# A change to a kernel

A Trainium2 kernel in raw Bass. Each change is traced through the code before it is run; then its result is given, and at the end why.

## The inputs

From the reference program:

~~~python
kernel_name = 'mk_decoder_postln_d2_seqx_r8_6c9b68'
~~~

The reference program's inputs, by name, type and shape:

~~~text
x: float32 [64, 128, 128]
fside_BxSxS_0: float32 [64, 128, 128]
ctx_1024: float32 [64, 120, 128]
L0_attn_wq: float32 [128, 1024]
L0_attn_wk: float32 [128, 1024]
L0_attn_wv: float32 [128, 1024]
L0_attn_wo: float32 [1024, 128]
L0_attn_q_norm_w: float32 [1024]
L0_attn_k_norm_w: float32 [1024]
L0_xattn_Wq: float32 [128, 128]
L0_xattn_bq: float32 [128]
L0_xattn_Wk: float32 [128, 128]
L0_xattn_bk: float32 [128]
L0_xattn_Wv: float32 [128, 128]
L0_xattn_bv: float32 [128]
L0_xattn_Wp: float32 [128, 128]
L0_xattn_bp: float32 [128]
L0_ffn_gate_w: float32 [128, 8]
L0_ffn_ew1: float32 [8, 128, 256]
L0_ffn_ew2: float32 [8, 128, 256]
L0_ffn_ew3: float32 [8, 256, 128]
L0_ffn_sw1: float32 [128, 256]
L0_ffn_sw2: float32 [128, 256]
L0_ffn_sw3: float32 [256, 128]
L1_attn_w_qkv: float32 [128, 384]
L1_attn_w_out: float32 [128, 128]
L1_xattn_Wq: float32 [128, 512]
L1_xattn_Wk: float32 [128, 512]
L1_xattn_Wv: float32 [128, 512]
L1_xattn_Wo: float32 [512, 128]
L1_xattn_bo: float32 [128]
L1_ffn_w_gate: float32 [512, 128]
L1_ffn_w_up: float32 [512, 128]
L1_ffn_w_down: float32 [128, 512]
~~~

## The kernel

This version passes the check below. Parts that the changes do not touch are left out, as marked.

~~~python
from contextlib import ExitStack
import numpy as np
import concourse.bass as bass
from concourse import mybir
F32 = mybir.dt.float32
BF16 = mybir.dt.bfloat16
U32 = mybir.dt.uint32
ALU = mybir.AluOpType
ACT = mybir.ActivationFunctionType
AX = mybir.AxisListType
P = 128
CTX = 120
WH = 8
NH = 16
HD = P // NH
EXPERTS = 8
# ... lines 17 to 26 left out
        self.slot, self.ring, self.count = r % ring, ring, count
# ... lines 28 to 37 left out
    def done(self, per=1, part=None):
        return self.p * (self.ring * per) + (self.slot * per + (per if part is None else part))
    def landed(self):
        return self.p * 16 + 16
def need(eng, sem, value):
    if not isinstance(value, int) or value > 0:
        eng.wait_ge(sem, value)
def looped(at):
    return not isinstance(at.p, int)
def keep_awake(pe, bank, weights, moving, times):
    for _ in range(times):
        pe.matmul(bank, weights, moving, start=True, stop=True)
# ... lines 50 to 57 left out
class Core:
# ... lines 59 to 62 left out
    def sb(self, name, shape, dtype=F32, ctx=None):
        count = int(np.prod(shape[1:]))
        if ctx is None or count >= 64 or dtype == U32:
            return (ctx or self.ctx).enter_context(self.nc.sbuf_tensor(name, shape, dtype))
        part = self.small[:, self.taken:self.taken + count]
        self.taken += count
        return part if len(shape) == 2 else part.rearrange("p (a b) -> p a b", a=shape[1])
# ... lines 70 to 75 left out
    def passed(self, last=False):
# ... lines 77 to 84 left out
def allocate(K):
    K.SS = K.ctx.enter_context(K.nc.psum_tensor("psS", [P, 2048], F32))
    K.S = [K.SS[:, 0:1024], K.SS[:, 1024:2048]]
    K.T = K.ctx.enter_context(K.nc.psum_tensor("psT", [P, 1024], F32))
    K.W = [K.T[:, 0:512], K.T[:, 512:1024]] + [K.ctx.enter_context(K.nc.psum_tensor(f"psW{i}", [P, 512], F32))[:] for i in (2, 3)]
    K.pr = [K.sb(f"pr{i}", [P, 1024]) for i in range(4)]
    K.ident = K.sb("ident", [P, P])
    K.identb = K.sb("identb", [P, P], BF16)
    K.alibi = K.sb("alibi", [P, WH * 48])
    K.causal = K.sb("causal", [P, 4 * P], BF16)
    K.quadmask = K.sb("quadmask", [P, 4])
    K.rope = K.sb("rope", [P, 4 * P])
    K.unround = K.sb("unround", [P, 1])
    K.emptied = K.ctx.enter_context(K.nc.semaphore("emptied"))
    K.zeros = K.sb("zeros", [P, 2, P])
    K.blank = K.sb("blank", [P, BLANKS, ROW])
    K.half = K.sb("half", [P, 2])
    K.eps = K.sb("eps", [P, 1])
    K.Mself = K.sb("Mself", [P, WH * P])
    K.Nself = K.sb("Nself", [P, WH * P])
    K.Gram = K.sb("Gram", [P, 2 * P])
    K.wide = K.sb("wide", [P, 3, 4 * P])
    K.wideo = K.sb("wideo", [P, 4, P])
    K.xw = K.sb("xw", [P, 4, P])
    K.xb = K.sb("xb", [P, 2])
    K.rowb = K.sb("rowb", [P, 3, P])
    K.rw = K.sb("rw", [P, 6, P])
    K.gate = K.sb("gate", [P, EXPERTS])
    K.e1 = K.sb("e1", [P, EXPERTS + 1, HID])
    K.e2 = K.sb("e2", [P, EXPERTS + 1, HID])
    K.e3 = K.sb("e3", [P, EXPERTS + 1, 2, P])
    K.tg = K.sb("tg", [P, INNER], BF16)
    K.tu = K.sb("tu", [P, INNER], BF16)
    K.td = K.sb("td", [P, 4, P], BF16)
    K.tmean = K.sb("tmean", [P, 3])
    K.tstep = K.sb("tstep", [P, 3])
def set_up(K, D):
    nc = K.nc
    with ExitStack() as ctx:
# ... lines 124 to 127 left out
        qk = K.sb("qk", [P, WH], F32, ctx)
# ... lines 129 to 132 left out
        banks = [K.S[0][:, 0:512], K.S[0][:, 512:1024], K.S[1][:, 0:512], K.S[1][:, 512:1024]] + K.W
        cols = lambda j: slice(j * P, (j + 1) * P)
        with nc.Block() as block:
            @block.sync
            def _(sp):
                sp.dma_start(wT[:, 0, :], D["t_wq"]).then_inc(w_in[0], 16)
                sp.dma_start(wT[:, 1, :], D["t_wk"]).then_inc(w_in[1], 16)
                for n, name in enumerate(("L0_attn_q_norm_w", "L0_attn_k_norm_w")):
                    sp.dma_start(qkw[:, n, :], D[name].rearrange("(h e) -> e h", e=P),
                                 allow_slow_non_contiguous=True).then_inc(norms_in, 16)
                sp.dma_start(K.ident[:], D["c_ident"]).then_inc(norms_in, 16)
# ... lines 144 to 160 left out
            def _(dve):
                dve.wait_ge(norms_in, 48)
                dve.tensor_copy(K.identb[:], K.ident[:])
                dve.tensor_tensor(qk[:], qkw[:, 0, :], qkw[:, 1, :], ALU.mult).then_inc(made, 1)
                dve.wait_ge(w_in[0], 16)
                dve.wait_ge(made, 1)
                for h in range(WH):
                    dve.tensor_scalar(wTs[:, cols(h)], wT[:, 0, cols(h)], qk[:, h:h + 1], None, ALU.mult).then_inc(made, 1)
# ... lines 169 to 217 left out
def attend_window(K, D, tag, x_dram, out_dram, nseq):
    nc = K.nc
    ring = 4
    GROUPS, KEYS, PLACE = 4, 48, 64
# ... lines 222 to 229 left out
    K.taken = 0
    with ExitStack() as ctx:
        def sb(name, shape, dtype=F32):
            return K.sb(tag + name, shape, dtype, ctx)
# ... lines 234 to 245 left out
        pr = K.pr
        nmax = [sb(f"nmax{i}", [P, WH]) for i in range(2)]
        tot = [sb(f"tot{i}", [P, WH]) for i in range(ring)]
        inv = [sb(f"inv{i}", [P, WH]) for i in range(ring)]
        pT = [sb(f"pT{i}", [P, 4 * P]) for i in range(2)]
# ... lines 251 to 263 left out
        S_ps, Y_ps, pT_ps, out_ps = sem("S_ps"), sem("Y_ps"), sem("pT_ps"), sem("out_ps")
        xM_sb, Y_sb, exped = sem("xM_sb"), sem("Y_sb"), sem("exped")
        sT_sb, pT_sb, squared, scaled = sem("sT_sb"), sem("pT_sb"), sem("squared"), sem("scaled")
        biased, maxed, inverted, summed = sem("biased"), sem("maxed"), sem("inverted"), sem("summed")
# ... lines 268 to 275 left out
        heads = lambda t: t[:, 0:WH * PLACE].rearrange("p (h k) -> p h k", k=PLACE)[:, :, 0:KEYS]
        group = lambda g: slice(32 * g, 32 * g + 32)
        with nc.Block() as block:
            @block.sync
            def _(sp):
                def step(c):
# ... lines 282 to 293 left out
                    if c.live and not looped(c):
                        for dst, src in late[3 * c.n:3 * c.n + 3] if c.n < 12 else ():
                            sp.dma_start(dst, src, allow_slow_non_contiguous=True).then_inc(late_in, 16)
# ... lines 297 to 299 left out
                    if l.live:
# ... lines 301 to 303 left out
                        own = x_dram[l.n].rearrange("(g k) d -> k g d", k=32)
                        for at in (0, PLACE):
                            sp.dma_start(near[l.slot][at + BEFORE:at + KEYS, :, :], own).then_inc(near_in[l.slot], 16)
                            sp.dma_start(near[l.slot][at:at + BEFORE, 1:GROUPS, :],
                                         own[32 - BEFORE:32, 0:GROUPS - 1, :]).then_inc(near_in[l.slot], 16)
                pipeline(sp, step, ring, nseq, *span)
                for dst, src in late[36:]:
                    sp.dma_start(dst, src, allow_slow_non_contiguous=True).then_inc(late_in, 16)
# ... lines 312 to 317 left out
            def _(pe):
                pe.wait_ge(cleared, CLEARED)
                def step(c):
# ... lines 321 to 344 left out
                    if b.live:
# ... lines 346 to 348 left out
                        for h in range(WH):
                            for i in range(GROUPS):
# ... lines 351 to 354 left out
                                if h == WH - 1:
                                    last.then_inc(S_ps, 1)
# ... lines 357 to 366 left out
                    if g.live:
                        need(pe, scaled, g.done())
                        pe.transpose(inputs[:, P:2 * P], xs[g.slot % 2][:], K.ident[:]).then_inc(sT_ps, 1)
                    if t.live:
# ... lines 371 to 373 left out
                        for i in range(GROUPS):
                            for k in range(2):
                                rows = slice(PLACE * k, PLACE * k + KEYS)
# ... lines 377 to 385 left out
            def _(act):
# ... lines 387 to 396 left out
                def exps(e, some):
                    if e.live:
# ... lines 399 to 404 left out
                        if some[-1] == WH - 1:
                            last.then_inc(exped, 1)
# ... lines 407 to 417 left out
            def _(dve):
                for i in range(ring):
                    dve.memset(sT[i][:, 0:BEFORE], 0.0).then_inc(cleared, 1)
                    dve.memset(pr[i][:, 0:WH * PLACE].rearrange("p (h k) -> p h k", k=PLACE)[:, :, KEYS:], 0.0).then_inc(cleared, 1)
                    for at in (0, PLACE):
                        dve.memset(near[i][at:at + BEFORE, 0, :], 0.0).then_inc(cleared, 1)
                def step(c):
# ... lines 425 to 427 left out
                    if t.live:
                        need(dve, Y_ps, (t - 2).done(2))
                        need(dve, pT_ps, t.done())
                        dve.tensor_copy(pT[t.slot % 2][:], turns[:]).then_inc(pT_sb, 1)
# ... lines 432 to 463 left out
                    if b.live:
                        need(dve, biased, b.done())
                        need(dve, exped, (b - 2).done())
                        dve.tensor_reduce(nmax[b.slot % 2][:], heads(pr[b.slot]), AX.X, ALU.max, negate=True).then_inc(maxed, 1)
# ... lines 468 to 508 left out
def attend_pairs(K, D, tag, x_dram, out_dram, nseq):
    nc = K.nc
    ring = 4
    J, DH = 4, 64
# ... lines 513 to 519 left out
    K.taken = 0
    with ExitStack() as ctx:
        def sb(name, shape, dtype=F32):
            return K.sb(tag + name, shape, dtype, ctx)
# ... lines 524 to 531 left out
        pr = K.pr
        nmax = [sb(f"nmax{i}", [P, WH]) for i in range(2)]
        tot = [sb(f"tot{i}", [P, WH]) for i in range(ring)]
        inv = [sb(f"inv{i}", [P, WH]) for i in range(ring)]
        pT = [sb(f"pT{i}", [P, WH * P]) for i in range(2)]
# ... lines 537 to 563 left out
        in_ps, proj_ps, S_ps, pT_ps, O_ps, V_ps, out_ps = (sem(n) for n in (
# ... lines 565 to 569 left out
        exped, tanhed, maxed, inverted, weighed = (sem(n) for n in (
# ... lines 571 to 579 left out
        cols = lambda j: slice(j * P, (j + 1) * P)
        rows = lambda half: slice(DH * half, DH * half + DH)
        def place(j, half):
            return (4 * half + j) * P
        with nc.Block() as block:
# ... lines 585 to 604 left out
            def _(pe):
                keep_awake(pe, W3, K.ident[:], K.wide[:, 0, :], 2)
                def step(c):
# ... lines 608 to 637 left out
                    if b.live:
                        need(pe, qk_sb, b.done(2))
                        need(pe, exped, (b - 1).done(2))
                        for j in range(J):
                            for half in range(2):
# ... lines 643 to 645 left out
                                if j == J - 1:
                                    last.then_inc(S_ps, 1)
# ... lines 648 to 672 left out
                    if a.live:
                        need(pe, x_in[a.slot], a.landed())
                        pe.transpose(W2[:, 0:P], x[a.slot][:], K.ident[:]).then_inc(in_ps, 1)
                    if n.live:
                        need(pe, xround, n.done(XR))
                        pe.transpose(W2[:, turned_x], xr[n.slot % 2][:], K.ident[:]).then_inc(xqT_ps, 1)
# ... lines 679 to 696 left out
            def _(act):
                def exps(b, places):
# ... lines 699 to 704 left out
                    for i in places:
                        last = act.activation(pr[b.slot][:, i * P:i * P + CTX], S0[:, i * P:i * P + CTX], ACT.Exp,
                                              bias=nmax[b.slot % 2][:, i:i + 1], accum_out=tot[b.slot][:, i:i + 1])
                        if i % 4 == 3:
                            last.then_inc(exped, 1)
                def step(c):
                    a, m, b, t, n, f, r = c + 3, c + 1, c, c - 3, c - 4, c - 5, c - 6
                    if t.live:
                        need(act, pT_ps, t.done(2))
                        need(act, O_ps, (t - 2).done(2))
                        act.copy(pT[t.slot % 2][0:CTX, inner:], W1[0:CTX, :]).then_inc(pT_sb[1], 1)
# ... lines 716 to 745 left out
            def _(dve):
                def step(c):
# ... lines 748 to 792 left out
                    if t.live:
                        need(dve, O_ps, (t - 2).done(2))
                        need(dve, pT_ps, t.done(2, 1))
                        dve.tensor_copy(pT[t.slot % 2][0:CTX, 0:inner], W0[0:CTX, :]).then_inc(pT_sb[0], 1)
# ... lines 797 to 800 left out
                    if n.live:
# ... lines 802 to 806 left out
                        dve.tensor_reduce(g[:, 0:1], xo[n.slot][:], AX.X, ALU.max, apply_absolute_value=True).then_inc(xround, 1)
# ... lines 808 to 815 left out
                    if b.live:
                        need(dve, S_ps, b.done(2))
                        need(dve, exped, (b - 2).done(2))
                        dve.tensor_reduce(nmax[b.slot % 2][:], S0[:].rearrange("p (h k) -> p h k", h=WH)[:, :, 0:CTX],
                                          AX.X, ALU.max, negate=True).then_inc(maxed, 1)
# ... lines 821 to 834 left out
                    if f.live:
                        need(dve, zround, f.done(ZR, 3))
                        dve.tensor_reduce(s[:, 1:2], z[:], AX.X, ALU.max, apply_absolute_value=True).then_inc(zround, 1)
                pipeline(dve, step, ring, nseq, *span)
            @block.gpsimd
            def _(pool):
                K.clear(pool)
                def weigh(w, half):
                    for i in range(4 * half, 4 * half + 4):
                        last = pool.tensor_scalar(pr[w.slot][:, i * P:i * P + CTX], pr[w.slot][:, i * P:i * P + CTX],
# ... lines 845 to 880 left out
def attend_narrow(K, D, tag, x_dram, out_dram, nseq):
    nc = K.nc
    units, G, J = 2, 4, 4
    part_rows = K.results[0:3 * nseq * P, :].rearrange("(i p a) d -> i p a d", p=P, a=3)
    ring, uring, ucount = 4, 4 * units, nseq * units
# ... lines 886 to 892 stand in the diff
        return looped(x) or 0 <= x.n < nseq + 2 + behind
    with ExitStack() as ctx:
        def sb(name, shape, dtype=F32):
            return K.sb(tag + name, shape, dtype, ctx)
# ... lines 897 to 908 left out
        qk = [sb(f"qk{i}", [P, 2 * P]) for i in range(ring)]
        spun = [sb(f"spun{i}", [P, 2, 2 * P]) for i in range(2)]
        Qm = [sb(f"Qm{i}", [P, J * P]) for i in range(2)]
        Vx = [sb(f"Vx{i}", [P, NH * 32 + 32]) for i in range(ring)]
        pr = K.pr
        nmax = [sb(f"nmax{i}", [P, 8]) for i in range(4)]
# ... lines 915 to 919 left out
        pT = [sb(f"pT{i}", [P, 1024]) for i in range(2)]
# ... lines 921 to 933 left out
        shared_ps, proj_ps, S_ps, pT_ps, O_ps, inv_ps = (sem(n) for n in (
            "shared_ps", "proj_ps", "S_ps", "pT_ps", "O_ps", "inv_ps"))
        shared_sb, invT_sb, oT_sb = (sem(n) for n in ("shared_sb", "invT_sb", "oT_sb"))
        pT_sb = [sem("pT_sb0"), sem("pT_sb1")]
        exped, halves, spun_sb, maxed, inverted, spread = (sem(n) for n in (
            "exped", "halves", "spun_sb", "maxed", "inverted", "spread"))
        summed, counted, meaned, normed = (sem(n) for n in ("summed", "counted", "meaned", "normed"))
        cleared, masked, eased, lnroot = sem("cleared"), sem("masked"), sem("eased"), sem("lnroot")
        W = K.W
        span = (-4 * units, 2 * ring * units, (nseq - 3) // ring * ring * units, (nseq + behind + 2) * units)
        wq, wk, wv, wout = (K.rw[:, n, :] for n in (0, 1, 2, 5))
        rows = lambda g: slice(32 * g, 32 * g + 32)
        with nc.Block() as block:
# ... lines 947 to 967 left out
            def _(pe):
                keep_awake(pe, W[3][:], K.ident[:], K.wide[:, 0, :], 8)
                pe.wait_ge(cleared, ring)
                def turn_sums(r):
                    if r.live and r.slot % units == units - 1:
                        k = item(r)
                        need(pe, spread, k.done())
                        pe.transpose(W[3][:, P:2 * P], invx[k.slot % 2][:], K.ident[:]).then_inc(inv_ps, 1)
                def turn_half(t, half):
                    if t.live:
                        need(pe, exped, t.done(2, half + 1))
                        need(pe, pT_sb[half], (t - 1).done())
                        for n in range(4):
                            last = pe.transpose(W[half][:, n * P:(n + 1) * P],
                                                pr[t.slot % 4][:, (4 * half + n) * P:(4 * half + n + 1) * P], K.ident[:])
                        last.then_inc(pT_ps, 1)
                def step(u):
                    t, j, i = u - 2, u.slot % units, item(u)
                    b, a = i + 1, i + 2
                    turn_half(t, 0)
                    if j == 0 and b.live:
                        need(pe, shared_sb, b.done())
                        for n, w in enumerate((wq, wk, K.rw[:, 3, :], K.rw[:, 4, :])):
                            last = pe.matmul(W[2][:, n * P:(n + 1) * P], w, xT[b.slot][:], start=True, stop=True)
                        last.then_inc(proj_ps, 1)
                    if j == units - 1 and bank(a):
# ... lines 994 to 1003 left out
                            last = pe.matmul(W[2][:, P:2 * P], xT[b.slot][:], wv, start=True, stop=True)
                        if a.live:
                            need(pe, pnormed, a.done())
                            last = pe.transpose(W[2][:, 2 * P:3 * P], x[a.slot][:], K.ident[:])
                        last.then_inc(shared_ps, 1)
# ... lines 1009 to 1028 stand in the diff
                        need(pe, pT_sb[1], t.done())
                        need(pe, oT_sb, (k - 1).done())
# ... lines 1031 to 1037 stand in the diff
                keep_awake(pe, K.S[0][:, 0:512], K.ident[:], K.wide[:, 0, :], 5)
            @block.scalar
            def _(act):
                def step(u):
                    e, t = u - 1, u - 2
                    if e.live:
                        need(act, maxed, e.done())
# ... lines 1045 to 1047 left out
                    for n, (g, m) in enumerate(heads((u.slot - 1) % units)):
                        if t.live and n == 4:
                            need(act, O_ps, (t - 2).done(J))
                            need(act, pT_ps, t.done(2))
                            act.copy(pT[t.slot % 2][:, 512:1024], W[1][:]).then_inc(pT_sb[1], 1)
# ... lines 1053 to 1059 stand in the diff
                pipeline(act, step, uring, ucount, *span)
            @block.vector
            def _(dve):
                for i in range(ring):
                    dve.memset(Vx[i][:], 0.0).then_inc(cleared, 1)
                dve.wait_ge(cleared, ring)
                def step(u):
                    t, j, i = u - 2, u.slot % units, item(u)
                    b, a = i + 1, i + 2
                    if t.live:
                        need(dve, O_ps, (t - 2).done(J))
                        need(dve, pT_ps, t.done(2, 1))
                        dve.tensor_copy(pT[t.slot % 2][:, 0:512], W[0][:]).then_inc(pT_sb[0], 1)
                        if j == units - 1:
                            k = item(t)
                            need(dve, exped, t.done(2))
# ... lines 1076 to 1084 left out
                    if r.live and r.slot % units == units - 1:
# ... lines 1086 to 1092 left out
                    if j == units - 1 and bank(a):
# ... lines 1094 to 1101 left out
                        if b.live:
                            need(dve, O_ps, (b - 4).done(units * J))
                            dve.tensor_copy(Vx[b.slot][:].rearrange("p (g r) -> p g r", g=G)[:, :, 0:P].rearrange(
                                "p g (m a) -> p g m a", a=32)[:, :, :, 0:HD],
                                W[2][:, P:2 * P].rearrange("p (g m d) -> p g m d", g=G, m=J))
# ... lines 1107 to 1114 left out
                    q = i + 3
                    if q.live and j == 0:
                        need(dve, pjoined, q.done())
                        dve.bn_stats(pstats[q.slot % 2][:], whole[q.slot % 2][:]).then_inc(pcounted, 1)
# ... lines 1119 to 1128 stand in the diff
            @block.gpsimd
            def _(pool):
                K.clear(pool)
                def step(u):
                    j, i = u.slot % units, item(u)
                    b, q, l, k, o = i + 1, i + 3, i + 4, i + (-1), i + (-behind)
# ... lines 1135 to 1145 stand in the diff
                                               ALU.mult).then_inc(masked, 1)
                        return
                    s, z = q.slot % 2, o.slot % 2
                    if k.live:
                        need(pool, inverted, k.done())
                        need(pool, inv_ps, (k - 2).done())
                        pool.tensor_tensor(invx[k.slot % 2][:].rearrange("p (h d) -> p h d", h=NH),
                                           inv[k.slot % 2][:].rearrange("p (h a) -> p h a", a=1).to_broadcast([P, NH, HD]),
# ... lines 1154 to 1190 left out
def attend_keys_major(K, D, tag, x_dram, routed, nseq):
    nc = K.nc
    ring = 4
    G, J, R = 4, 4, 4
    gain = HD ** -0.5
    sizes = (CTX, P)
    places = (slice(0, CTX), slice(CTX, CTX + P))
    S = [K.SS[:, 512 * i:512 * i + 512] for i in range(3)]
    T = [K.T[:, 0:512], K.T[:, 512:1024], K.SS[:, 1536:2048]]
    turn = (0, 1, 2, 0, 1, 2, 0, 1)
    before = (6, 7, 5, 0, 1, 2, 3, 4)
    W0, W1 = K.W[2], K.W[3]
    K.taken = 0
    with ExitStack() as ctx:
        def sb(name, shape, dtype=F32):
            return K.sb(tag + name, shape, dtype, ctx)
# ... lines 1207 to 1213 left out
        Qm = [sb(f"Qm{i}", [P, J * P]) for i in range(ring)]
        Vx = [sb(f"Vx{i}", [P, 2, G, P]) for i in range(ring)]
        PT = K.pr
        nmax = [sb(f"nmax{i}", [P, G * J]) for i in range(2)]
# ... lines 1218 to 1241 left out
        in_ps, proj_ps, S_ps, nb_ps, T_ps, ctx_ps, O_ps, Ot_ps, oT_ps, y_ps = (sem(n) for n in (
            "in_ps", "proj_ps", "S_ps", "nb_ps", "T_ps", "ctx_ps", "O_ps", "Ot_ps", "oT_ps", "y_ps"))
        in_sb, qk_sb, v_sb, nb_sb, exped, O_sb, oT_sb = (sem(n) for n in (
            "in_sb", "qk_sb", "v_sb", "nb_sb", "exped", "O_sb", "oT_sb"))
        cleared, ready, masked, put_ctx, split, maxed = (sem(n) for n in (
# ... lines 1247 to 1254 left out
        rows = lambda g: slice(32 * g, 32 * g + 32)
# ... lines 1256 to 1270 left out
        with nc.Block() as block:
# ... lines 1272 to 1301 left out
            def _(pe):
# ... lines 1303 to 1305 left out
                def scores(c, r):
# ... lines 1307 to 1325 left out
                    for n in range(2):
# ... lines 1327 to 1333 left out
                        if c.live:
                            pe.matmul(to[:, 256:256 + CTX + P], Qm[c.slot][rows(g), P * j0 + P:P * j0 + 2 * P],
                                      xf[c.slot][rows(g), every], start=True, stop=True).then_inc(S_ps, 1)
                def weigh(t, ck):
# ... lines 1338 to 1345 left out
                    for j in range(J):
                        for g in range(G):
                            cols = slice(0, P) if j < 3 else slice(P, 2 * P)
# ... lines 1349 to 1353 left out
                def step(c):
# ... lines 1355 to 1372 left out
                    if a.live:
                        need(pe, x_in[a.slot], a.p * 32 + 32)
                        pe.transpose(W0[:, 0:P], x[a.slot][:], K.ident[:]).then_inc(in_ps, 1)
# ... lines 1376 to 1385 left out
                    if n.live:
                        need(pe, scaled, n.done(2))
                        pe.transpose(W0[:, 384:512], O[n.slot % 2][:], K.ident[:]).then_inc(oT_ps, 1)
# ... lines 1389 to 1391 left out
                    if o.live:
                        need(pe, O_sb, o.done())
                        pe.transpose(W1[:, 2 * P:3 * P], OT[o.slot % 2][:, 0:P], K.ident[:])
                        pe.transpose(W1[:, 3 * P:4 * P], OT[o.slot % 2][:, P:2 * P], K.ident[:]).then_inc(Ot_ps, 1)
# ... lines 1396 to 1410 left out
            def _(act):
                act.wait_ge(ready, 2)
                def exps(c, r):
                    t, k, ck, _, _, _ = round_of(c, r)
                    if t.live:
                        need(act, O_ps if ck == 1 else ctx_ps, (t - 1).done(G))
                        for n in range(2):
                            need(act, T_ps, t.done(2 * R, 2 * k + 1 + n))
                            act.activation(PT[k][0:sizes[ck], 512 * n:512 * n + 512], T[turn[2 * r + n]][0:sizes[ck], :],
                                           ACT.Exp).then_inc(exped, 1)
# ... lines 1421 to 1447 left out
            def _(dve):
# ... lines 1449 to 1456 left out
                def maxima(c, r):
                    _, _, _, _, sg, j0 = round_of(c, r)
                    if c.live:
                        need(dve, split, (c - 2).done(5))
                        for n in range(2):
                            need(dve, S_ps, c.done(2 * R, 2 * r + n + 1))
                            src = S[turn[2 * r + n]].rearrange("p (j k) -> p j k", j=2)[:, :, 0:CTX + P]
                            dve.tensor_reduce(nmax[c.slot % 2][:, J * sg[n] + j0:J * sg[n] + j0 + 2], src, AX.X, ALU.max,
                                              negate=True).then_inc(maxed, 1)
                def step(c):
# ... lines 1467 to 1477 left out
                    if n.live:
# ... lines 1479 to 1482 left out
                        dve.tensor_tensor(d[:, :, 3, :], second[:, :, 0:HD],
                                          r[:, :, 3:4].to_broadcast([P, G, HD]), ALU.mult).then_inc(scaled, 1)
# ... lines 1485 to 1589 left out
def experts_sparse(K, D, tag, routed, nseq):
# ... lines 1591 to 1601 left out
    K.taken = 0
    with ExitStack() as ctx:
        def sb(name, shape, dtype=F32):
            return K.sb(tag + name, shape, dtype, ctx)
# ... lines 1606 to 1615 left out
        both = sb("both", grid, BF16)
# ... lines 1617 to 1628 left out
        earlier = sb("earlier", [nseq, nseq, EXPERTS], BF16)
# ... lines 1630 to 1637 left out
        xbT = [sb(f"xbT{i}", [P, P]) for i in range(ring)]
        bth = [sb(f"bth{i}", [P, T]) for i in range(2)]
        bgh = sb("bgh", [P, T])
        bgu = [sb(f"bgu{i}", [P, 2, P]) for i in range(2)]
# ... lines 1642 to 1648 stand in the diff
        gating, exped, sums_ps, rank_ps = (sem(n) for n in ("gating", "exped", "sums_ps", "rank_ps"))
        placed, owned, relabelled = sem("placed"), sem("owned"), sem("relabelled")
        scattered = [sem(f"scattered{i}") for i in range(2)]
        h_ps, hu_ps, out_ps, tanhed, opened, gated, added = (sem(n) for n in (
# ... lines 1653 to 1658 left out
        W = K.W
        G, R = W[0], W[1]
# ... lines 1661 to 1663 left out
        def over_s(v):
            return v.to_broadcast(grid)
        def over_e(v):
            return v.rearrange("p (a e) -> p a e", a=1).to_broadcast(grid)
        with nc.Block() as block:
            @block.sync
            def _(sp):
                sp.dma_start(route[:], D["c_route"]).then_inc(consts_in, 16)
                sp.dma_start(token[:], D["c_token"]).then_inc(consts_in, 16)
                for t, name in enumerate(("t_gate", "t_up", "t_down")):
                    sp.dma_start(tern[t], D[name]).then_inc(late_in, 16)
                sp.dma_start(causal, D["c_causal"]).then_inc(late_in, 16)
# ... lines 1676 to 1690 left out
            def _(pe):
                def place():
                    pe.wait_ge(gating, 14)
                    for e in range(EXPERTS):
                        last = pe.matmul(G[0:nseq, e:e + 1], both[:, :, e], onesb[:, 0:1], start=True, stop=True)
                    last.then_inc(sums_ps, 1)
                    pe.wait_ge(gating, 16)
                    for h in range(2):
                        pe.matmul(G[:, EXPERTS * (1 + h):EXPERTS * (2 + h)], member[0:nseq, h, :], sums, start=True, stop=True)
# ... lines 1700 to 1702 left out
                def shared(u):
                    t = u - 2
                    if u.live:
                        turned = of_pair(routed.xT[:], u).rearrange("p a d -> p (a d)")
                        for w, at0, read, signal in ((K.e1, 0, opened, h_ps), (K.e2, 512, gated, hu_ps)):
                            need(pe, read, (u - 2).done())
                            for blk in range(2):
                                last = pe.matmul(K.S[u.slot % 2][:, at0 + blk * T:at0 + (blk + 1) * T],
# ... lines 1711 to 1724 left out
                keep_awake(pe, W[2], K.ident[:], K.wide[:, 0, :], 6)
# ... lines 1726 to 1732 left out
                def step(b):
# ... lines 1734 to 1737 left out
                    if b.live:
# ... lines 1739 to 1743 left out
                        pe.matmul(K.S[b.slot % 2][:, 0:T], xbT[b.slot % ring][:],
                                  K.e1[:, bass.ds(e, 1), :].rearrange("p a f -> p (a f)"), start=True, stop=True).then_inc(bh_ps, 1)
                        need(pe, bgT_sb, (b - 2).done())
                        pe.matmul(K.S[b.slot % 2][:, 512:512 + T], xbT[b.slot % ring][:],
# ... lines 1748 to 1752 left out
                    if g.live:
                        need(pe, bgated, g.done())
                        for blk in range(2):
                            last = pe.transpose(K.S[g.slot % 2][:, 768 + blk * P:768 + (blk + 1) * P],
                                                bgu[g.slot % 2][:, blk, :], K.ident[:])
# ... lines 1758 to 1765 left out
                                             start=(blk == 0), stop=(blk == 1))
                        last.then_inc(bout_ps, 1)
                    if a.live:
                        need(pe, bT_sb, (a - 2).done())
# ... lines 1770 to 1779 stand in the diff
                act.activation(ex[:], gap[:], ACT.Exp).then_inc(exped, 1)
                def shared(u):
                    need(act, h_ps, u.done())
                    need(act, opened, (u - 2).done())
                    act.activation(th[u.slot % 2][:], K.S[u.slot % 2][:, 0:2 * T], ACT.Tanh, scale=0.5).then_inc(tanhed, 1)
                pipeline(act, shared, ring, pairs, 0, ring, pairs, pairs)
                def step(b):
                    a, g, t = b + 2, b - 1, b - 2
                    if b.live:
                        need(act, bh_ps, b.done())
                        need(act, bopened, (b - 2).done())
                        act.activation(bth[b.slot % 2][:], K.S[b.slot % 2][:, 0:T], ACT.Tanh, scale=0.5).then_inc(btanhed, 1)
                    if g.live:
                        need(act, bgT_ps, g.done())
                        need(act, bout_ps, (g - 2).done())
                        act.copy(bguT[g.slot % 2][:].rearrange("p b t -> p (b t)"), K.S[g.slot % 2][:, 768:1024]).then_inc(bgT_sb, 1)
# ... lines 1796 to 1806 left out
            def _(dve):
# ... lines 1808 to 1811 left out
                dve.tensor_reduce(top[:], logits[:], AX.X, ALU.max).then_inc(gating, 1)
# ... lines 1813 to 1817 left out
                dve.tensor_reduce(at[:], hits[:], AX.X, ALU.max).then_inc(gating, 1)
# ... lines 1819 to 1824 left out
                dve.tensor_reduce(nxt[:], logits[:], AX.X, ALU.max).then_inc(gating, 1)
# ... lines 1826 to 1830 left out
                dve.tensor_reduce(at[:], hits[:], AX.X, ALU.max).then_inc(gating, 1)
# ... lines 1832 to 1839 left out
                dve.tensor_copy(sums, G[0:nseq, 0:EXPERTS])
# ... lines 1841 to 1843 left out
                dve.wait_ge(exped, 1)
# ... lines 1845 to 1854 left out
                dve.tensor_reduce(blocks[:], many[:], AX.X, ALU.add).then_inc(gating, 1)
                dve.wait_ge(gating, 21)
                for h in range(2):
                    dve.tensor_tensor(upto[:, h], blocks[:, h * EXPERTS:(h + 1) * EXPERTS, :].rearrange(
                        "p e a -> p a e").to_broadcast([P, EXPERTS, EXPERTS]), lower, ALU.mult).then_inc(gating, 1)
                dve.wait_ge(gating, 23)
                dve.tensor_reduce(ends[:], upto[:].rearrange("p h e f -> p (h e) f"), AX.X, ALU.add).then_inc(gating, 1)
# ... lines 1862 to 1868 left out
                for h in range(2):
                    dve.tensor_tensor(rank[:, h * hseq:(h + 1) * hseq, :],
                                      R[:, h * hseq * EXPERTS:(h + 1) * hseq * EXPERTS].rearrange("p (s e) -> p s e", e=EXPERTS),
                                      starts[:, h * EXPERTS:(h + 1) * EXPERTS, :].rearrange("p e a -> p a e").to_broadcast(
# ... lines 1873 to 1877 left out
                dve.tensor_reduce(top[:], first[:], AX.X, ALU.add).then_inc(gating, 1)
                dve.tensor_reduce(nxt[:], second[:], AX.X, ALU.add).then_inc(gating, 1)
# ... lines 1880 to 1884 left out
                for h in range(2):
                    dve.tensor_tensor(past[:, h], ends[0:1, h * EXPERTS:(h + 1) * EXPERTS, :].rearrange(
                        "p e a -> p a e").to_broadcast([1, few, EXPERTS]), count[0:1, 0:few].rearrange(
                        "p (b a) -> p b a", a=1).to_broadcast([1, few, EXPERTS]), ALU.is_le).then_inc(gating, 1)
                dve.wait_ge(gating, 35)
                dve.tensor_reduce(owner[0:1], past[:].rearrange("p h b e -> p (h b) e"), AX.X, ALU.add).then_inc(gating, 1)
                dve.wait_ge(gating, 36)
                dve.tensor_copy(expert[:], owner[0:1].rearrange("p b a -> p (b a)")).then_inc(owned, 1)
                def shared(u):
                    t = u - 2
                    if u.live:
                        need(dve, tanhed, u.done())
                        need(dve, gated, (u - 1).done())
                        dve.scalar_tensor_tensor(out=gh[:], in0=th[u.slot % 2][:], scalar=1.0, in1=K.S[u.slot % 2][:, 0:2 * T],
# ... lines 1899 to 1902 left out
                        dve.tensor_tensor(gu[u.slot % 2][:].rearrange("p b t -> p (b t)"), gh[:], K.S[u.slot % 2][:, 2 * T:4 * T],
# ... lines 1904 to 1911 left out
                def step(b):
                    if b.live:
                        need(dve, btanhed, b.done())
                        need(dve, bgated, (b - 1).done())
                        dve.scalar_tensor_tensor(out=bgh[:], in0=bth[b.slot % 2][:], scalar=1.0, in1=K.S[b.slot % 2][:, 0:T],
# ... lines 1917 to 1920 left out
                        dve.tensor_tensor(bgu[b.slot % 2][:].rearrange("p b t -> p (b t)"), bgh[:],
                                          K.S[b.slot % 2][:, 512:512 + T], ALU.mult).then_inc(bgated, 1)
                pipeline(dve, step, deep, nblocks, *bspan)
                dve.wait_ge(late_in, 64)
                dve.memset(ones, 1.0).then_inc(totals, 1)
                for t in range(3):
                    dve.tensor_reduce(tabs[:, t:t + 1], tern[t], AX.X, ALU.add, apply_absolute_value=True).then_inc(totals, 1)
                for t in range(2):
                    w = K.rw[:, t, :].rearrange("p (h a d) -> p h a d", h=NH, a=2)
                    r = K.rw[:, 3 + t, :].rearrange("p (h a d) -> p h a d", h=NH, a=2)
# ... lines 1931 to 1937 stand in the diff
                dve.reciprocal(tsc[:], K.tmean[:]).then_inc(ternary, 1)
                dve.tensor_scalar(K.tstep[:, 0:1], K.tmean[:, 0:1], 0.5, None, ALU.mult)
                dve.tensor_scalar(K.tstep[:, 2:3], K.tmean[:, 2:3], 1.0 / 127.0, None, ALU.mult)
                dve.wait_ge(ternary, 2)
# ... lines 1942 to 1947 left out
                for t, dst in enumerate((K.tg[:], K.tu[:], K.td[:].rearrange("p b n -> p (b n)"))):
                    dve.tensor_scalar(dst, ternq[t], -1.0, None, ALU.max)
            @block.gpsimd
            def _(pool):
# ... lines 1952 to 1954 left out
                def scatter(h, n):
                    k, s = n // hseq, h * hseq + n % hseq
                    if n == hseq:
                        there = slice(h * hseq, (h + 1) * hseq)
# ... lines 1959 to 1974 left out
def constants(nseq):
    f = np.float32
    q, k = np.arange(P)[:, None], np.arange(P)[None, :]
    rel = k - q
    slopes = np.array([2.0 ** -h for h in range(WH)], f)
    key = q // 32 * 32 - 16 + np.arange(48)[None, :]
    alibi = np.where((key > q) | (key < q - 16) | (key < 0), f(-1e9), slopes[:, None, None] * (key - q).astype(f)).astype(f)
    inv_freq = (1.0 / 10000.0 ** (np.arange(0, HD, 2, dtype=f) / f(HD))).astype(f)
    freqs = (np.arange(P, dtype=f)[:, None] * inv_freq[None, :]).astype(f)
    spin = [np.tile(fn(freqs).astype(f).T, (2 * NH, 1)) for fn in (np.cos, np.sin)]
    gain = f(HD ** -0.5)
    return {
        "c_ident": np.eye(P, dtype=f),
        "c_alibi": np.ascontiguousarray(alibi.transpose(1, 0, 2).reshape(P, WH * 48)),
        "c_route": np.concatenate([
            (q < k).astype(f), np.tile(EXPERTS - np.arange(EXPERTS, dtype=f), (P, 1)),
            np.tile((np.arange(EXPERTS)[None, :] <= np.arange(EXPERTS)[:, None]).astype(f).reshape(1, -1), (P, 1)),
            np.tile(np.arange(2 * P + 8, dtype=f), (P, 1)),
            np.pad(((q < k) & (q // (nseq // 2) == k // (nseq // 2))).astype(f)[:, 0:nseq], ((0, 0), (0, P - nseq))),
            np.repeat((q // (nseq // 2) == np.arange(2)[None, :]).astype(f), P, 1)], 1),
# ... lines 1995 to 2001 stand in the diff
def turned(a):
    lay = np.ascontiguousarray
    return {
        **{f"t_{name}": lay(a[key].transpose(0, 2, 1)) for name, key in (
            ("x", "x"), ("fside", "fside_BxSxS_0"), ("ctx", "ctx_1024"))},
        **{f"t_{name}": lay(a[f"L0_attn_{name}"].reshape(P, WH, P).transpose(2, 1, 0).reshape(P, WH * P))
           for name in ("wq", "wk", "wv")},
        "t_gate": lay(a["L1_ffn_w_gate"].T), "t_up": lay(a["L1_ffn_w_up"].T),
        "t_down": lay(a["L1_ffn_w_down"].reshape(P, 4, P).transpose(2, 1, 0).reshape(P, INNER)),
    }
def build(nc, D, out, nseq):
    with ExitStack() as ctx:
        K = Core(nc, ctx)
        allocate(K)
        K.slots = nc.dram_tensor("slots", [(2 * nseq + 16) * P, ROW], F32, kind="Internal").ap()
        K.results = nc.dram_tensor("results", [(3 * nseq + BLANKS) * P, P], F32, kind="Internal").ap()
# ... lines 2018 to 2020 left out
        with ExitStack() as held:
            R = Routed(K, nseq, held)
# ... lines 2023 to 2026 left out
def kernel(**inputs):
    import concourse.bacc as bacc
    from concourse.bass_utils import run_bass_kernel_spmd
    arrays = {name: np.ascontiguousarray(a) for name, a in inputs.items()}
# ... lines 2031 to 2040 left out
~~~

## The check

Each version is built for the chip and then run in the instruction-level simulator with its race detector on. The run must end, and the outputs must be finite and agree with the reference within bounds. A version can fail by a data race, a semaphore race, a deadlock, NaN or inf, wrong values, a read of memory that it has not written, or a refusal by the build. The simulator fills memory that was never written with NaN and refuses most reads of bytes that still belong to an earlier tile. The race detector takes semaphore waits and drains, with what follows from them, as order. Queue order serves between TensorE's matmuls and transposes, except in the row-tile case below; on another engine it does not order a compute instruction's write after an earlier compute instruction's read, whatever the distance. It also counts as data races, when nothing orders them, two engines on one PSUM bank and 32-partition quadrant, reads included; two matmuls from different row tiles of one tiling mode into one bank and quadrant; and two Pool instructions in which different Q7 cores both read or both write the same 16 partitions, the cores being counted from each operand's start partition. A wait on an engine's compute instruction covers its earlier compute instructions. Most reads of SBUF or PSUM bytes last written under another tensor's name are refused, padding included.

## Change 1, to the kernel above

~~~diff
--- before.py
+++ after.py
@@ -886,7 +886,9 @@
     behind = 2
     K.taken = 0
     def heads(j):
-        return [(2 * j + i, m) for i in range(2) for m in range(J)]
+        return [(g, (g + 2 * j + i) % J) for i in range(2) for g in range(G)]
+    def scores_of(j):
+        return K.SS[:].rearrange("p (g u i k) -> p u i g k", g=G, u=units, i=2)[:, j]
     def item(u):
         return At(u.p, u.slot // units, ring, nseq)
     def bank(x):
@@ -1009,20 +1011,19 @@
                     turn_half(t, 1)
                     if u.live:
                         need(pe, exped, (u - 2).done(2))
-                        for half in range(2):
-                            pe.matmul(K.S[u.slot % 2][:, 512 * half:512 * half + 512], K.identb[:], K.causal[:],
-                                      start=True, stop=False)
+                        for g in (0, 2, 1, 3):
+                            for c in range(2):
+                                own, queries = (slice(64 * n, 64 * n + 64) for n in (g // 2, c))
+                                pe.matmul(K.SS[queries, 512 * g + 256 * j:512 * g + 256 * j + 256], K.identb[own, own],
+                                          K.causal[own, 256 * c:256 * c + 256], start=True, stop=False)
                     turn_sums(u - 3)
                     if u.live:
                         need(pe, masked, i.done())
-                        for m in range(J):
-                            for half in range(2):
-                                g = 2 * j + half
-                                last = pe.matmul(K.S[u.slot % 2][:, 512 * half + m * P:512 * half + (m + 1) * P],
-                                                 Qm[i.slot % 2][rows(g), m * P:(m + 1) * P], qk[i.slot][rows(g), P:2 * P],
-                                                 start=False, stop=(m == J - 1))
-                                if m == J - 1:
-                                    last.then_inc(S_ps, 1)
+                        for n, (g, m) in enumerate(heads(j)):
+                            last = pe.matmul(scores_of(j)[:, n // G, g, :], Qm[i.slot % 2][rows(g), m * P:(m + 1) * P],
+                                             qk[i.slot][rows(g), P:2 * P], start=False, stop=(n >= G))
+                            if n >= G:
+                                last.then_inc(S_ps, 1)
                     if t.live:
                         k, tj = item(t), t.slot % units
                         need(pe, pT_sb[0], t.done())
@@ -1031,7 +1032,8 @@
                         for n, (g, m) in enumerate(heads(tj)):
                             h = J * g + m
                             last = pe.matmul(W[3][rows(m), 0:P], Vx[k.slot][:, 32 * h:32 * h + 32],
-                                             pT[t.slot % 2][:, n * P:(n + 1) * P], start=(g == 0), stop=(g == G - 1))
+                                             pT[t.slot % 2][:, n * P:(n + 1) * P],
+                                             start=(tj == 0 and n < J), stop=(tj == units - 1 and n >= J))
                             if n >= 4:
                                 last.then_inc(O_ps, 1)
                 pipeline(pe, step, uring, ucount, *span)
@@ -1053,7 +1055,7 @@
                         if e.live:
                             cols = slice(n * P, (n + 1) * P)
                             at = G * m + g
-                            last = act.activation(pr[e.slot % 4][:, cols], K.S[e.slot % 2][:, cols], ACT.Exp,
+                            last = act.activation(pr[e.slot % 4][:, cols], scores_of(e.slot % units)[:, n // G, g, :], ACT.Exp,
                                                   bias=nmax[e.slot % 4][:, n:n + 1], accum_out=tot[k.slot][:, at:at + 1])
                             if n % 4 == 3:
                                 last.then_inc(exped, 1)
@@ -1119,10 +1121,9 @@
                         need(dve, pcounted, q.done())
                         need(dve, peased, (q - 2).done())
                     if u.live:
-                        need(dve, S_ps, u.done(2))
+                        need(dve, S_ps, u.done(G))
                         need(dve, exped, (u - 4).done(2))
-                        src = K.S[u.slot % 2][:].rearrange("p (n k) -> p n k", k=P)
-                        dve.tensor_reduce(nmax[u.slot % 4][:], src, AX.X, ALU.max, negate=True).then_inc(maxed, 1)
+                        dve.tensor_reduce(nmax[u.slot % 4][:].rearrange("p (i g) -> p i g", i=2), scores_of(j), AX.X, ALU.max, negate=True).then_inc(maxed, 1)
                     if q.live and j == 0:
                         dve.bn_aggr(pmv[q.slot % 2][:], pstats[q.slot % 2][:]).then_inc(pmeaned, 1)
                 pipeline(dve, step, uring, ucount, *span)
@@ -1135,11 +1136,11 @@
                     if j == 0:
                         if b.live:
                             need(pool, halves, b.done(2))
-                            need(pool, S_ps, (b - 4).done(2 * units))
+                            need(pool, S_ps, (b - 4).done(G * units))
                             s = b.slot % 2
                             pool.tensor_tensor(qk[b.slot][:], spun[s][:, 0, :], spun[s][:, 1, :], ALU.add).then_inc(spun_sb, 1)
                             need(pool, spun_sb, b.done())
-                            need(pool, S_ps, (b - 2).done(2 * units))
+                            need(pool, S_ps, (b - 2).done(G * units))
                             pool.tensor_tensor(Qm[s][:].rearrange("p (j q) -> p j q", j=J),
                                                qk[b.slot][:, 0:P].rearrange("p (j q) -> p j q", j=1).to_broadcast([P, J, P]),
                                                K.quadmask[:].rearrange("p (j q) -> p j q", q=1).to_broadcast([P, J, P]),
@@ -1642,7 +1643,7 @@
         bguT = [sb(f"bguT{i}", [P, 2, P]) for i in range(2)]
         ob = [sb(f"ob{i}", [P, P]) for i in range(ring)]
         tern, ternq = ([K.pr[t][:, half * INNER:(half + 1) * INNER] for t in range(3)] for half in range(2))
-        causal, ones = K.pr[3][:, 0:P], K.pr[3][:, P:2 * P]
+        causal, ones = K.pr[3][:, 0:2 * P], K.pr[3][:, 2 * P:3 * P]
         tabs, tsc = sb("tabs", [P, 3]), sb("tsc", [P, 3])
         late_in, totals, mean_ps, ternary = sem("late_in"), sem("totals"), sem("mean_ps"), sem("ternary")
         consts_in = sem("consts_in")
@@ -1770,10 +1771,10 @@
                         need(pe, xb_in[a.slot], a.landed())
                         pe.transpose(W[a.slot % 2][:, 0:P], xb[a.slot][:, 0:P], K.ident[:]).then_inc(bT_ps, 1)
                 pipeline(pe, step, deep, nblocks, *bspan)
-                keep_awake(pe, K.S[0][:, 0:512], K.ident[:], K.wide[:, 0, :], 12)
                 pe.wait_ge(totals, 4)
                 pe.wait_ge(bT_sb, nblocks)
                 pe.matmul(W[0][:, 0:3], ones, tabs[:], start=True, stop=True).then_inc(mean_ps, 1)
+                keep_awake(pe, K.S[0][:, 0:512], K.ident[:], K.wide[:, 0, :], 12)
             @block.scalar
             def _(act):
                 act.wait_ge(gating, 15)
@@ -1931,7 +1932,7 @@
                     dve.tensor_scalar(r[:, :, 0, :], w[:, :, 1, :], -1.0, None, ALU.mult)
                     dve.tensor_copy(r[:, :, 1, :], w[:, :, 0, :])
                 for h in range(4):
-                    dve.tensor_copy(K.causal[:, h * P:(h + 1) * P], causal)
+                    dve.tensor_copy(K.causal[:, h * P:(h + 1) * P], causal[:, h // 2 * P:(h // 2 + 1) * P])
                 dve.wait_ge(mean_ps, 1)
                 dve.tensor_scalar(K.tmean[:], W[0][:, 0:3], 1.0 / (INNER * P), 1e-5, ALU.mult, ALU.max).then_inc(ternary, 1)
                 dve.wait_ge(ternary, 1)
@@ -1995,7 +1996,8 @@
         "c_token": (3 * (P * np.arange(nseq)[None, :] + q)).astype(np.uint32),
         "c_spare": np.stack([3 * P * nseq + P * np.arange(BLANKS)[None, :] + q, 0 * q + np.zeros((1, BLANKS))], 2).reshape(
             P, -1).astype(np.uint32),
-        "c_causal": np.where(rel > 0, f(-255 * 2.0 ** 120), f(0)).astype(f),
+        "c_causal": np.tile(np.where(rel > 0, f(-255 * 2.0 ** 120), f(0)).astype(f).reshape(2, 64, P).swapaxes(0, 1).reshape(
+            64, 2 * P), (2, 1)),
         "c_quadmask": (np.arange(P)[:, None] % 32 // HD == np.arange(4)[None, :]).astype(f),
         "c_rope": np.ascontiguousarray(np.concatenate([spin[0] * gain, spin[0], spin[1] * gain, spin[1]], 1)),
     }
~~~

### Trace

1. Hunks in order.
 - `heads(j)` becomes (g, (g+2j+i)%4), and the new `scores_of(j)` views `K.SS` as g, u, i, k.
 - PE causal matmuls: four banks, 64×64 pieces of `identb` and `causal`.
 - PE score matmuls: target `scores_of(j)`, with four `S_ps` increments per unit.
 - PE output matmuls: new `start`/`stop` on W[3].
 - ACT exp: source becomes `scores_of(e.slot % units)`.
 - DVE maximum: waits `u.done(G)`, source `scores_of(j)`, output viewed as (i g).
 - Pool: two `S_ps` waits use G*units.
 - Experts: `causal` is 256 wide, `ones` moves to columns 256:384, `keep_awake` moves after the mean matmul, and the copies use `h // 2`.
 - Constants: `c_causal` is folded to [128, 256].

2. Head order. For j=0, i=0 the pairs are (0,0),(1,1),(2,2),(3,3); for i=1 they are (0,1),(1,2),(2,3),(3,0). For j=1 they are (0,2),(1,3),(2,0),(3,1), then (0,3),(1,0),(2,1),(3,2). All 16 pairs appear once. n = 4i+g, which matches `scores_of(j)[:, n // G, g, :]`. `at = G*m+g` and `h = J*g+m` follow from the pair itself, so no head is mislabelled.

3. Score layout. `K.SS` has 2048 fp32 columns, four banks of 512. The address is 512g + 256u + 128i + k. Bank g therefore holds both unit 0 (columns 0:256) and unit 1 (columns 256:512). The old `K.S[u.slot % 2]` gave even units banks 0,1 and odd units banks 2,3. Each unit now touches all four.

4. Causal values. Original row q of the mask lies at folded row q%64, block q//64, and is tiled to both partition halves. The copies make `K.causal` blocks c0,c0,c1,c1. For c=1, columns 256:512 give two copies of the mask for queries 64:128. `identb[own, own]` is a 64×64 identity for either half. The output is [64,256] at partitions 64c, columns 512g+256j. Shapes and values agree.

5. Does the mask's `start=True` destroy other sums? It clears bits over bank g on the quadrants written. Unit u-1 in that bank is already fully summed, and the Trainium skill's PSUM page says only bits are cleared, not data. The following score matmuls find set bits on all four quadrants of this unit's columns and add. Score matmuls of row tile g go only to bank g, so tiles of one 32-row mode never share a bank. The two mask matmuls in a bank share one 64-row tile. The numbers survive.

6. Output sums. At tj=0, n=0..3 visits each m once with `start`; later ones accumulate until tj=1. `turn_sums(u - 3)` transposes into W[3] only when r's unit is 1, so u is even and t=u-2 has tj=0. It precedes the new group's start and cannot clear its bits midway. `O_ps` still gets four per unit.

7. Counts. `S_ps` rises on n=4..7, four per unit, and DVE waits `u.done(4)`: 4 for unit 0, 8 for unit 1. Pool waits 8 per item. The printed consumers agree. DVE's source is [P,2,4,128] and its output [P,2,4], three free dimensions at most.

8. Can PE write a bank while ACT reads it? Before the mask, PE waits `need(pe, exped, (u - 2).done(2))`. Take u=2 (j=0): the wait is for exps of unit 0, value 2. PE then writes columns 512g..512g+255 in every bank. In the same step ACT has e=u-1=1, reading columns 512g+256.. of banks 0..3, and its only printed condition is `maxed` for unit 1. That becomes true after unit 1's scores, which PE issued in step 1. Nothing printed makes PE in step 2 wait for exps of unit 1.

9. Search for another covering wait. `turn_half` waits exped of t=u-2 and `pT_sb` of t-1=u-3. For unit u-3, ACT raises `pT_sb[1]` in its step u-1, between exps of u-2, so this says nothing about exps of u-1. The `masked` wait is on Pool and stands after the mask matmuls. `shared_sb` for b at even u is input preparation; its producer lines are left out, but ACT's exps of u-1 are in the printed ACT loop and their last four come even after the pT copy of its step u. The final `pT_sb` waits of step u follow the mask and score writes. The exps of n=4..7 signal only through the second `exped` of u-1, first required by PE in step u+1. The left-out PE lines 994 to 1003 lie under `j == units - 1`, so they do not stand in an even step.

10. The same for DVE. The maximum of u reads all four banks after `S_ps` of u and `exped` of u-4. ACT's exps of u-1 read those same banks on all 128 partitions. With u=2, DVE waits for nothing about unit 1's exps other than what PE's chain carries. PE's last scores of unit 2 do not wait for them either. Two engines reading one bank and quadrant also collide; the PSUM page says reads against reads are included. In the old layout the two units sat in different banks, and that distance was the protection.

11. Remaining places. The experts' `causal` ends at column 256 and `ones` takes 256:384 of a 1024-wide `pr[3]`; `memset(ones)` still precedes `totals`. `keep_awake` on K.S[0] now comes after more waits than before, and the mean matmul writes another bank. `c_causal` and its destination are both [128,256]. These close.

12. Forecast. The arithmetic looks finite and right, and counters can progress. The unordered pairs of steps 8 and 10 occur on almost every unit: PE writes against ACT reads, and DVE reads against ACT reads, on one bank and quadrant with no wait. The race detector should report a PSUM bank conflict first.

Verdict before the run: it fails with a data race (chance of passing: 5 in 100).

### Result

The version failed with a data race.

~~~text
PsumBankConflict: PSUM bank conflict (core 0): DVE READ(psS) and the earlier PE WRITE(psS) both use PSUM bank 0, partitions 0-31, and nothing orders them: the earlier instruction is PE instruction #10351 and engine DVE is only synchronized with PE instructions through #10336.
Prior Instruction I-13922 :  PE Matmult out=[dt.float32@psS_set+384:[[2048, 128], [1, 128]]] in=[dt.float32@self1_qk0_set+128:[[256, 32], [1, 128]], dt.float32@self1_Qm0_set+384:[[512, 32], [1, 128]]] start_tensor_calc=False stop_tensor_calc=True tile_size=(32, 128) tile_position=(0, 0)  update:S[self1_S_ps]++1
Current Instruction I-16054 : DVE TensorReduce wait:S[self1_S_ps]>=4 out=[dt.float32@small_set+20:[[512, 128], [1, 8]]] in=[dt.float32@psS_set:[[2048, 128], [128, 2], [512, 4], [1, 128]]] op=AluOpType.max axis=AxisListType.X negate=True  update:S[self1_maxed]++1
~~~

## Trying a fix

The DVE maximum has base `psS_set` and waits `S_ps` >= 4, so it is unit 0's. The PE matmul writes `psS_set+384` = 256 + 128 from `Qm0` columns 384 on: unit 1, n=4, (g, m) = (0, 3), in bank 0. DVE is covered only through #10336, not #10351. Step 8 found the missing order against ACT; this is its DVE side. `scores_of` puts both units in all four banks, yet PE still waits for `exped` of `u - 2`, so unit 1 meets no such wait. With both units in all four banks, a repair can hold PE until unit u-1's maximum and exps are read. `exped` of `u - 1` supplies both, because the exps wait on `maxed`, and it also closes step 10's pair, since DVE's `S_ps` wait follows it. Separate banks for two units, each with one bank per row tile g, would need eight.

~~~diff
--- before.py
+++ after.py
@@ -1011,5 +1011,5 @@
                     turn_half(t, 1)
                     if u.live:
-                        need(pe, exped, (u - 2).done(2))
+                        need(pe, exped, (u - 1).done(2))
                         for g in (0, 2, 1, 3):
                             for c in range(2):
~~~

PE's masks for u now follow all exps of u-1, hence its maximum, and DVE's maximum of u follows those masks. The new risk is a deadlock. ACT in step u needs `pT_ps` of u-2, which both `turn_half` calls raise before the new wait, and `O_ps` of u-4, raised two steps earlier; DVE's maximum of u-1 needs scores already issued. Left-out ACT and DVE lines, or an `S_ps` count there, could still hide a second fault. Chance of passing: 87 in 100.

The patched version passed the check.

The pass confirms that `exped` of u-1 cures the fault, with no deadlock and with values within bounds. It keeps the four-bank layout and gives up the overlap of PE's masks and scores for u with the exps of u-1. The wait is somewhat coarse, since bank g is last read by the exp n = 4+g. No run tested the experts and constants hunks alone, and the patched version was not run on a chip.

## Why change 1 failed

The deciding rule, that two engines may not use one PSUM bank and quadrant unordered, is in the check's text and the Trainium skill's PSUM page. Before the change, `K.S[u.slot % 2]` kept adjacent units in different banks, so a wait for u-2 sufficed. The page measures collisions even on disjoint columns, so a chip would be harmed whenever the accesses overlap in time (not run).

The trace in hindsight. The forecast was right. Steps 3 and 8 decided it: all four banks hold both units, while PE's wait reaches only u-2. Two details were loose. In step 1 only the `identb` pieces are 64×64; those of `causal` are 64×256, as step 4's output shape has it. In step 8 `maxed` is not the only printed condition for all eight exps: those of n=4..7 also stand behind ACT's `pT_ps` wait for unit 0. That wait does not hold PE back, so the conclusion stands.

The pair reported is one the trace did not name: PE writing a unit while DVE takes the maximum of the one before. Steps 8, 10 and 12 named PE against ACT and DVE against ACT. The failing run stopped before testing those. The patched version orders all three pairs with one wait.

Step 6 assumed that nothing unseen clears W[3] between the two units of a group; PE lines in the odd step are left out, so that rested on them. The failing run did not settle the values in steps 4 to 6. The patched version keeps those lines, and its outputs agreed with the reference within bounds.

To carry over. When a change re-lays PSUM scores so that consecutive pipeline units share banks, recheck each wait that was spaced for the old bank alternation, against every reader of the neighbouring unit: the maximum on DVE as well as the exps on ACT, beginning with the first trips, where the wait is empty.
